# A change to a kernel

A Trainium2 kernel in Tile for eight cores. Each change is traced through the code before it is run; then its result is given, and at the end why.

## The inputs

From the reference program:

~~~python
kernel_name = 'mk_xattn_ffn_d1_seqx_r2_7ed6f2'
~~~

The reference program's inputs, by name, type and shape, before any split over the cores:

~~~text
x: bfloat16 [16, 224, 512]
ctx_1024: bfloat16 [16, 750, 512]
L0_xattn_Wq: bfloat16 [512, 512]
L0_xattn_Wk: bfloat16 [512, 512]
L0_xattn_Wv: bfloat16 [512, 512]
L0_xattn_Wo: bfloat16 [512, 512]
L0_ffn_W_sw: bfloat16 [512, 8]
L0_ffn_b_sw: bfloat16 [8]
L0_ffn_W1: bfloat16 [8, 512, 2048]
L0_ffn_b1: bfloat16 [8, 2048]
L0_ffn_W2: bfloat16 [8, 2048, 512]
L0_ffn_b2: bfloat16 [8, 512]
~~~

## The kernel

This version passes the check below.

~~~python
import concourse.bass as bass
from concourse import masks, mybir
BF = mybir.dt.bfloat16
F32 = mybir.dt.float32
I32 = mybir.dt.int32
U32 = mybir.dt.uint32
ACT = mybir.ActivationFunctionType
ALU = mybir.AluOpType
ENG = mybir.EngineType
R8 = ("core_a", "core_b", "hbm")
D = 512
NB = 2
L = 224
ST = 6
SK = 125
TT = 4
TP = 112
NT = 32
FF = 2048
E = 8
DW = D // 2
ROW = DW + 2
BIG = 8192.0
QN = (128, 128, 128, 64)
GROUPS = [list(range(8))]
def input_shard_spec():
    return {
        "x": (R8, None, None),
        "ctx_1024": (R8, None, None),
        "L0_ffn_W1": (R8, None, None),
        "L0_ffn_b1": (R8, None),
        "L0_ffn_W2": (R8, None, None),
        "L0_ffn_b2": (R8, None),
    }
def kernel(tc, ins, outs):
    nc = tc.nc
    out = outs[0].rearrange("b l d -> (b l) d")
    x = ins["x"].rearrange("b l d -> (b l) d")
    ctx = ins["ctx_1024"].rearrange("b s d -> (b s) d")
    wd = {n: ins["L0_xattn_W" + n] for n in "kqvo"}
    wsw = ins["L0_ffn_W_sw"]
    bsw = ins["L0_ffn_b_sw"]
    w1 = ins["L0_ffn_W1"].rearrange("e d f -> (e d) f")
    b1 = ins["L0_ffn_b1"].rearrange("e f -> (e f)")
    w2 = ins["L0_ffn_W2"].rearrange("e f d -> (e f) d")
    b2 = ins["L0_ffn_b2"]
    xr = nc.dram_tensor("xr", [E, TT, TP, ROW], I32)
    with (
        tc.sbuf_pool(name="const", bufs=1) as cp,
        tc.sbuf_pool(name="work", bufs=3) as wp,
        tc.psum_pool(name="ps_big", bufs=3) as pb,
        tc.psum_pool(name="ps_small", bufs=2) as psm,
    ):
        rcnt = cp.tile([2 * E, E], BF, name="rcnt")
        ridx = cp.tile([128, E, 4], F32, name="ridx")
        idx_all = cp.tile([128, 8, 4], I32, name="idx_all")
        rows_all = [cp.tile([128, QN[q] // 16, D], BF, name="rows_all%d" % q) for q in range(4)]
        with (
            tc.collective(
                replica_groups=GROUPS,
                shared_outs=[xr[:, :, :, :], rcnt[:], ridx[:], idx_all[:]] + [r[:] for r in rows_all],
                sems=9,
            ) as cc,
            tc.manual_schedule(engines={ENG.PE, ENG.Activation, ENG.DVE, ENG.Pool}),
        ):
            _body(tc, nc, cc, cp, wp, pb, psm, out, x, ctx, wd, wsw, bsw, w1, b1, w2, b2, xr, rcnt, ridx, idx_all, rows_all)
def _body(tc, nc, cc, cp, wp, pb, psm, out, x, ctx, wd, wsw, bsw, w1, b1, w2, b2, xr, rcnt, ridx, idx_all, rows_all):
    V, S, P, G = nc.vector, nc.scalar, nc.tensor, nc.gpsimd
    pid = nc.vector.partition_id()
    early_cm = tc.sbuf_pool(name="early", bufs=1)
    ep = early_cm.__enter__()
    w_sb = {n: ep.tile([128, 4, D], BF, name="w_sb_" + n) for n in "kqv"}
    wv_ = {n: wd[n].rearrange("(m p) i -> p m i", p=128) for n in "kqvo"}
    ctx_sb = [ep.tile([SK, ST, D], BF, name="ctx_sb%d" % b, tag="ctx_sb") for b in range(1)]
    ctx_v = ctx.rearrange("(b p t) d -> p b t d", b=NB, t=ST)
    x_sb = cp.tile([TP, TT, D], BF, name="x_sb")
    x_v = x.rearrange("(j p) d -> p j d", p=TP)
    nc.sync.dma_start(out=w_sb["k"][:, 0], in_=wv_["k"][:, 0])
    nc.scalar.dma_start(out=x_sb[:, 0:2], in_=x_v[:, 0:2])
    nc.sync.dma_start(out=ctx_sb[0][:], in_=ctx_v[:, 0])
    nc.scalar.dma_start(out=w_sb["q"][:, 0], in_=wv_["q"][:, 0])
    nc.sync.dma_start(out=w_sb["v"][:], in_=wv_["v"])
    nc.sync.dma_start(out=w_sb["k"][:, 1:], in_=wv_["k"][:, 1:])
    nc.sync.dma_start(out=w_sb["q"][:, 1:], in_=wv_["q"][:, 1:])
    nc.sync.dma_start(out=x_sb[:, 2:4], in_=x_v[:, 2:4])
    wsw_sb = cp.tile([128, 4, E], BF, name="wsw_sb")
    nc.sync.dma_start(out=wsw_sb[:], in_=wsw.rearrange("(k p) e -> p k e", p=128))
    bsw_sb = cp.tile([TP, E], BF, name="bsw_sb")
    nc.sync.dma_start(out=bsw_sb[:], in_=bsw[:].partition_broadcast(TP))
    b1_sb = cp.tile([16, 128], BF, name="b1_sb")
    nc.sync.dma_start(out=b1_sb[:], in_=b1.rearrange("(t p) -> t p", p=128))
    b2_sb = cp.tile([128, D], BF, name="b2_sb")
    nc.sync.dma_start(out=b2_sb[:], in_=b2[0, :].partition_broadcast(128))
    w1_sb = cp.tile([128, 4, FF], BF, name="w1_sb")
    nc.sync.dma_start(out=w1_sb[:], in_=w1.rearrange("(k p) f -> p k f", p=128))
    w2_sb = cp.tile([128, 16, D], BF, name="w2_sb")
    nc.sync.dma_start(out=w2_sb[:], in_=w2.rearrange("(k p) d -> p k d", p=128))
    ident = cp.tile([128, 128], BF, name="ident")
    ones = cp.tile([128, 128], BF, name="ones")
    G.memset(ones[:], 1.0)
    G.affine_select(out=ident[:], in_=ones[:], pattern=[[1, 128]], compare_op=ALU.is_equal, fill=0.0, base=0, channel_multiplier=-1)
    mhalf = cp.tile([128, 1], F32, name="mhalf")
    G.memset(mhalf[:], -0.5)
    tri = cp.tile([128, 128], BF, name="tri")
    G.affine_select(out=tri[:], in_=ones[:], pattern=[[1, 128]], compare_op=ALU.is_ge, fill=0.0, base=0, channel_multiplier=-1)
    warm = cp.tile([1, 1], F32, name="warm")
    S.activation(out=warm[:], in_=mhalf[:1], func=ACT.Sigmoid)
    def late_consts():
        c = {}
        c["iota_e"] = cp.tile([TP, E], U32, name="iota_e")
        G.iota(c["iota_e"][:], pattern=[[1, E]], base=0, channel_multiplier=0)
        c["iota_p"] = cp.tile([TP, 128], BF, name="iota_p")
        G.iota(c["iota_p"][:], pattern=[[1, 128]], base=1, channel_multiplier=0, allow_small_or_imprecise_dtypes=True)
        c["thr"] = cp.tile([TP, 5], F32, name="thr")
        G.iota(c["thr"][:], pattern=[[128, 5]], base=1, channel_multiplier=0, allow_small_or_imprecise_dtypes=True)
        G.memset(c["thr"][:, 4:5], 449.0)
        c["row_p"] = cp.tile([TP, 1], F32, name="row_p")
        G.iota(c["row_p"][:], pattern=[[0, 1]], base=0, channel_multiplier=1, allow_small_or_imprecise_dtypes=True)
        tab = cp.tile([TP, NT], F32, name="tab")
        G.iota(tab[:], pattern=[[TP, NT]], base=TP, channel_multiplier=0, allow_small_or_imprecise_dtypes=True)
        c["row_t"] = cp.tile([TP, TT], F32, name="row_t")
        V.tensor_copy(out=c["row_t"][:], in_=tab[:, bass.ds(pid * TT, TT)])
        low = cp.tile([2 * E, E, TP], BF, name="low")
        G.memset(low[:], 1.0)
        G.affine_select(out=low[:], in_=low[:], pattern=[[2, E], [0, TP]], compare_op=ALU.is_ge, fill=0.0, base=-1, channel_multiplier=-1)
        c["lower"] = cp.tile([2 * E, TP], BF, name="lower")
        V.tensor_copy(out=c["lower"][:], in_=low[:].rearrange("p r m -> p (r m)")[:, bass.ds(pid * TP, TP)])
        c["pick"] = cp.tile([TP, 2, 2], BF, name="pick")
        G.memset(c["pick"][:], 0.0)
        for h in range(2):
            G.memset(c["pick"][:, h, h:h + 1], 1.0)
        for q in range(4):
            G.memset(xg[q][:], 0)
        return c
    xg = [cp.tile([128, ROW], I32, name="xg%d" % q) for q in range(4)]
    bt = cp.tile([TP, 2, E, ROW], I32, name="bt")
    wT = {n: cp.tile([128, 4, D], BF, name="wT_" + n) for n in "kqvo"}
    ctxT = ep.tile([128, 4, NB, ST, SK], BF, name="ctxT")
    xnT = cp.tile([128, 4, TT, TP], BF, name="xnT")
    kT = ep.tile([128, 4, NB, ST, SK], BF, name="kT")
    v_sb = ep.tile([SK, NB, ST, D], BF, name="v_sb")
    qT = cp.tile([128, 4, NB, L], BF, name="qT")
    oT = cp.tile([128, 4, NB, L], BF, name="oT")
    def copy_v(o, i):
        V.tensor_copy(out=o, in_=i)
    def copy_s(o, i):
        S.copy(out=o, in_=i)
    def copy_g(o, i):
        G.tensor_copy(out=o, in_=i)
    def small(shape, dt, name):
        return psm.tile(shape, dt, name=name, tag="small")
    def big(shape, dt, name):
        return pb.tile(shape, dt, name=name, tag="big")
    def transpose_w(n, m, alloc=small, cp_=copy_v):
        ps = alloc([128, 4, 128], BF, "ps_t")
        for i in range(4):
            P.transpose(ps[:, i], w_sb[n][:, m, i * 128:(i + 1) * 128], ident[:])
        cp_(wT[n][:, :, m * 128:(m + 1) * 128], ps[:])
    def transpose_ctx(b, i, alloc=small, cp_=copy_v):
        ps = alloc([128, 6, 128], BF, "ps_t")
        for t in range(ST):
            P.transpose(ps[:, t, :SK], ctx_sb[b][:, t, i * 128:(i + 1) * 128], ident[:SK, :SK])
        cp_(ctxT[:, i, b], ps[:, :, :SK])
    def ln_stats(src, n, nm):
        st = wp.tile([128, 6], F32, name="st_" + nm, tag="st", bufs=4)
        V.bn_stats(out=st[:n], in_=src)
        mv = wp.tile([128, 2], F32, name="mv_" + nm, tag="mv", bufs=4)
        V.bn_aggr(out=mv[:n], in_=st[:n])
        ve = wp.tile([128, 1], F32, name="ve_" + nm, tag="ve", bufs=4)
        V.tensor_scalar(out=ve[:n], in0=mv[:n, 1:2], scalar1=1e-5, scalar2=None, op0=ALU.add)
        rs = wp.tile([128, 1], F32, name="rs_" + nm, tag="rs", bufs=4)
        G.tensor_tensor(out=rs[:n], in0=ve[:n], in1=mhalf[:n], op=ALU.pow)
        return mv, ve, rs
    def transpose_rows(dst, src, n, alloc=small, cp_=copy_v):
        ps = alloc([128, 4, 128], BF, "ps_r")
        for i in range(4):
            P.transpose(ps[:, i, :n], src[:, i * 128:(i + 1) * 128], ident[:n, :n])
        cp_(dst, ps[:, :, :n])
    xln = {}
    def x_stats(j):
        xln[j] = ln_stats(x_sb[:, j], TP, "x")
    def x_norm(j):
        mv, _, rs = xln.pop(j)
        xn = wp.tile([TP, D], BF, name="xn", bufs=2)
        V.tensor_scalar(out=xn[:], in0=x_sb[:, j], scalar1=mv[:TP, 0:1], scalar2=rs[:TP], op0=ALU.subtract, op1=ALU.mult)
        xln[j] = xn
    def x_t(j, alloc=small, cp_=copy_v):
        transpose_rows(xnT[:, :, j, :], xln.pop(j), TP, alloc, cp_)
    def proj_k(b, m, hf, alloc=small, cp_=copy_v):
        ps = alloc([128, 3 * SK], F32, "ps_k")
        for i in range(4):
            P.matmul(ps[:], lhsT=wT["k"][:, i, m * 128:(m + 1) * 128], rhs=ctxT[:, i, b, hf * 3:hf * 3 + 3, :], start=(i == 0), stop=(i == 3))
        cp_(kT[:, m, b, hf * 3:hf * 3 + 3, :], ps[:])
    def proj_v(b, t, alloc=small):
        ps = alloc([SK, D], F32, "ps_v")
        for i in range(4):
            P.matmul(ps[:], lhsT=ctxT[:, i, b, t, :], rhs=wT["v"][:, i, :], start=(i == 0), stop=(i == 3))
        copy_v(v_sb[:, b, t, :], ps[:])
    def proj_q(m, b, alloc=small, cp_=copy_v):
        ps = alloc([128, L], F32, "ps_q")
        for i in range(4):
            P.matmul(ps[:], lhsT=wT["q"][:, i, m * 128:(m + 1) * 128], rhs=xnT[:, i, 2 * b:2 * b + 2, :], start=(i == 0), stop=(i == 3))
        cp_(qT[:, m, b], ps[:])
    pts = {}
    def scores(g):
        b, m, tp = g // 12, (g % 12) // 3, g % 3
        scs = [big([SK, 2, 512], F32, "sc") for _ in range(2)]
        for t2 in range(2):
            for hh in range(4):
                P.matmul(
                    scs[hh // 2][:, hh % 2, t2 * L:(t2 + 1) * L],
                    lhsT=kT[hh * 32:(hh + 1) * 32, m, b, tp * 2 + t2, :],
                    rhs=qT[hh * 32:(hh + 1) * 32, m, b, :],
                    start=True, stop=True,
                )
        pts[g] = []
        for hp in range(2):
            pt = wp.tile([SK, 2, 2, L], BF, name="pt", bufs=12)
            S.activation(out=pt[:].rearrange("p a b l -> p a (b l)"), in_=scs[hp][:, :, :2 * L], func=ACT.Sigmoid, scale=32.0 ** -0.5)
            pts[g].append(pt)
    o_ps = {}
    def av(g):
        b, m, tp = g // 12, (g % 12) // 3, g % 3
        if tp == 0:
            o_ps[0] = small([128, L], F32, "o_ps")
        for t2 in range(2):
            t = tp * 2 + t2
            for hh in range(4):
                P.matmul(
                    o_ps[0][hh * 32:(hh + 1) * 32, :],
                    lhsT=v_sb[:, b, t, m * 128 + hh * 32:m * 128 + (hh + 1) * 32],
                    rhs=pts[g][hh // 2][:, hh % 2, t2, :],
                    start=(t == 0), stop=(t == ST - 1),
                )
        del pts[g]
        if tp == 2:
            copy_v(oT[:, m, b, :], o_ps[0][:])
    x1f = cp.tile([TP, 2, D], F32, name="x1f")
    xrow = cp.tile([TP, TT, ROW], I32, name="xrow")
    onehot = cp.tile([TP, TT, E], BF, name="onehot")
    csum = cp.tile([TP, E], F32, name="csum")
    K = {}
    def router_consts():
        ps = small([TP, E], F32, "ps_c")
        for i in range(4):
            P.matmul(ps[:], lhsT=ones[:, :TP], rhs=wsw_sb[:, i, :], start=(i == 0), stop=(i == 3))
        copy_v(csum[:], ps[:])
    class Half:
        def __init__(self, b):
            self.b = b
            self.x1b = [wp.tile([TP, D], BF, name="x1b", bufs=2) for _ in range(2)]
            self.x1T = [wp.tile([128, 4, TP], BF, name="x1T", bufs=2) for _ in range(2)]
            self.mv = cp.tile([TP, 2, 2], F32, name="mv%d" % b)
            self.st = cp.tile([TP, 2, 6], F32, name="st%d" % b)
            self.x1 = [None, None]
        def wo(self, lh, ps, m0, m1):
            for m in range(m0, m1):
                P.matmul(ps, lhsT=oT[:, m, self.b, lh * TP:(lh + 1) * TP], rhs=wT["o"][:, m, :], start=(m == 0), stop=False)
            if m1 == 4:
                P.matmul(ps, lhsT=ident[:TP, :TP], rhs=x_sb[:, 2 * self.b + lh], start=False, stop=True)
        def stats(self, lh, src):
            V.bn_stats(out=self.st[:, lh], in_=src)
        def scales(self):
            b, mv = self.b, self.mv
            for lh in range(2):
                V.bn_aggr(out=mv[:, lh], in_=self.st[:, lh])
            ve = cp.tile([TP, 2], F32, name="ve%d" % b)
            V.tensor_scalar(out=ve[:], in0=mv[:, :, 1], scalar1=1e-5, scalar2=None, op0=ALU.add)
            self.rs = cp.tile([TP, 2], F32, name="rs%d" % b)
            G.tensor_tensor(out=self.rs[:], in0=ve[:], in1=mhalf[:TP, 0:1].to_broadcast([TP, 2]), op=ALU.pow)
            meta = xrow[:, 2 * b:2 * b + 2, DW:].bitcast(F32)
            V.tensor_copy(out=meta[:, :, 1], in_=mv[:, :, 0])
            t0 = cp.tile([TP, 2, E], F32, name="t0%d" % b)
            V.tensor_tensor(out=t0[:], in0=csum[:].unsqueeze(1).to_broadcast([TP, 2, E]), in1=mv[:, :, 0:1].to_broadcast([TP, 2, E]), op=ALU.mult)
            V.tensor_tensor(out=meta[:, :, 0], in0=ve[:], in1=self.rs[:], op=ALU.mult)
            t1 = cp.tile([TP, 2, E], F32, name="t1%d" % b)
            V.tensor_tensor(out=t1[:], in0=bsw_sb[:].unsqueeze(1).to_broadcast([TP, 2, E]), in1=meta[:, :, 0:1].to_broadcast([TP, 2, E]), op=ALU.mult)
            self.off = cp.tile([TP, 2, E], F32, name="off%d" % b)
            V.tensor_tensor(out=self.off[:], in0=t0[:], in1=t1[:], op=ALU.subtract)
            self.nmr = cp.tile([TP, 2], F32, name="nmr%d" % b)
            V.scalar_tensor_tensor(out=self.nmr[:], in0=mv[:, :, 0], scalar=-1.0, in1=self.rs[:], op0=ALU.mult, op1=ALU.mult)
        def norm(self, lh, src, on_act):
            dst = xrow[:, 2 * self.b + lh, :DW].bitcast(BF)
            if on_act:
                S.activation(out=dst, in_=src, func=ACT.Identity, bias=self.nmr[:, lh:lh + 1], scale=self.rs[:, lh:lh + 1])
            else:
                G.tensor_scalar(out=dst, in0=src, scalar1=self.rs[:, lh:lh + 1], scalar2=self.nmr[:, lh:lh + 1], op0=ALU.mult, op1=ALU.add)
        def transposes(self, lh, alloc, cp_):
            transpose_rows(self.x1T[lh][:], self.x1b[lh], TP, alloc, cp_)
        def logits(self):
            lps = small([TP, 2, E], F32, "lps")
            for lh in range(2):
                for i in range(4):
                    P.matmul(lps[:, lh], lhsT=self.x1T[lh][:, i, :], rhs=wsw_sb[:, i, :], start=(i == 0), stop=(i == 3))
            lg = cp.tile([TP, 2, E], F32, name="lg%d" % self.b)
            V.tensor_tensor(out=lg[:], in0=lps[:], in1=self.off[:], op=ALU.subtract)
            mx = cp.tile([TP, 2, 8], F32, name="mx%d" % self.b)
            ix = cp.tile([TP, 2, 8], U32, name="ix%d" % self.b)
            for lh in range(2):
                V.max(out=mx[:, lh], in_=lg[:, lh])
            for lh in range(2):
                V.max_index(out=ix[:, lh], in_max=mx[:, lh], in_values=lg[:, lh])
            V.tensor_tensor(out=onehot[:, 2 * self.b:2 * self.b + 2], in0=K["iota_e"][:].unsqueeze(1).to_broadcast([TP, 2, E]), in1=ix[:, :, 0:1].to_broadcast([TP, 2, E]), op=ALU.is_equal)
        def send(self, lh):
            j = 2 * self.b + lh
            cc.remote_dma_broadcast_einops(xr[:, j], xrow[:, j], remote_sem=cc.sems[self.b], repeat="R p d -> S R p d")
    halves = [None, None]
    def fin0_a(lh):
        if lh == 0:
            halves[0] = Half(0)
        hf = halves[0]
        ps = small([TP, D], F32, "ps_wo")
        hf.wo(lh, ps[:], 0, 4)
        copy_v(x1f[:, lh], ps[:])
        copy_g(hf.x1b[lh][:], x1f[:, lh])
        hf.stats(lh, x1f[:, lh])
    def fin0_b():
        hf = halves[0]
        hf.scales()
        for lh in range(2):
            hf.norm(lh, x1f[:, lh], False)
            hf.send(lh)
    def baseline_load(h):
        for j in range(2):
            nc.sync.dma_start(out=bt[:, j], in_=xr[:, 2 * h + j].rearrange("c p d -> p c d"))
    def baseline(h, on_act):
        dst = out.rearrange("(c h j p) d -> h j p c d", c=E, h=NB, j=2)[h]
        sp1 = wp.tile([TP, 2, E, 1], F32, name="sp1", bufs=1)
        mt = bt[:, :, :, DW:].bitcast(F32)
        for j in range(2):
            if on_act:
                S.add(sp1[:, j], mt[:, j, :, 0:1], 1.0)
            else:
                V.tensor_scalar(out=sp1[:, j], in0=mt[:, j, :, 0:1], scalar1=1.0, scalar2=None, op0=ALU.add)
            for c in range(E):
                y = bt[:, j, c, :DW].bitcast(BF)
                if on_act:
                    S.activation(out=y, in_=y, func=ACT.Identity, scale=sp1[:, j, c], bias=mt[:, j, c, 1:2])
                else:
                    V.tensor_scalar(out=y, in0=y, scalar1=sp1[:, j, c], scalar2=mt[:, j, c, 1:2], op0=ALU.mult, op1=ALU.add)
                if c % 4 == 3:
                    nc.sync.dma_start(out=dst[j, :, c - 3:c + 1], in_=bt[:, j, c - 3:c + 1, :DW].bitcast(BF))
    transpose_w("k", 0, big)
    x_stats(0)
    x_stats(1)
    x_norm(0)
    x_norm(1)
    transpose_ctx(0, 0, big, copy_s)
    transpose_ctx(0, 1, big, copy_s)
    x_t(0, big, copy_v)
    x_t(1, big, copy_v)
    transpose_ctx(0, 2, big, copy_s)
    transpose_ctx(0, 3, big, copy_v)
    transpose_w("q", 0, big)
    proj_k(0, 0, 0, big, copy_s)
    proj_q(0, 0, big)
    proj_k(0, 0, 1, big, copy_s)
    ctx_sb.append(ep.tile([SK, ST, D], BF, name="ctx_sb1", tag="ctx_sb"))
    nc.sync.dma_start(out=ctx_sb[1][:], in_=ctx_v[:, 1])
    K.update(late_consts())
    def load_wo():
        w_sb["o"] = ep.tile([128, 4, D], BF, name="w_sb_o", tag="w_sb_v")
        nc.sync.dma_start(out=w_sb["o"][:], in_=wv_["o"])
    work = []
    def add(ns, due, f, first=0):
        work.append((ns, due, first, f))
    for m in range(4):
        add(240, 99, lambda m=m: transpose_w("v", m))
    add(0, 99, load_wo)
    for t in range(2):
        add(1050, 99, lambda t=t: proj_v(0, t))
    for m in range(1, 4):
        due = 3 * m - 2
        add(240, due, lambda m=m: transpose_w("k", m))
        add(240, due, lambda m=m: transpose_w("q", m))
        add(770, due, lambda m=m: proj_k(0, m, 0))
        add(460, due, lambda m=m: proj_q(m, 0))
        add(770, due, lambda m=m: proj_k(0, m, 1))
        if m == 1:
            for t in range(2, 6):
                add(1050, 4, lambda t=t: proj_v(0, t))
                if t in (3, 4):
                    add(0, 99, lambda t=t: x_stats(t - 1))
        if m == 2:
            add(0, 99, lambda: x_norm(2))
            add(0, 99, lambda: x_norm(3))
    for i in range(4):
        add(360, 10, lambda i=i: transpose_ctx(1, i))
    for j in (2, 3):
        add(240, 10, lambda j=j: x_t(j))
    for m in range(4):
        due = 10 + 3 * m
        add(770, due, lambda m=m: proj_k(1, m, 0))
        add(460, due, lambda m=m: proj_q(m, 1))
        add(770, due, lambda m=m: proj_k(1, m, 1))
        if m == 0:
            for mm in range(4):
                add(240, 99, lambda mm=mm: transpose_w("o", mm))
            for t in range(6):
                add(1050, 99, lambda t=t: proj_v(1, t))
            add(60, 99, router_consts)
        if m == 1:
            for lh in range(2):
                add(1300, 99, lambda lh=lh: fin0_a(lh), first=15)
        if m == 2:
            add(0, 99, fin0_b)
            for lh in range(2):
                add(240, 99, lambda lh=lh: halves[0].transposes(lh, small, copy_v))
            add(200, 99, lambda: halves[0].logits())
    n_slots = 24
    todo = []
    for g in range(n_slots):
        scores(g)
        todo.append(g)
        if g >= 5:
            if len(todo) > 3:
                for _ in range(3):
                    av(todo.pop(0))
        left = sum(w[0] for w in work)
        budget = left / max(1, n_slots - 1 - g)
        used = 0
        while work and (work[0][1] <= g or used < budget) and work[0][2] <= g:
            ns, due, first, f = work.pop(0)
            f()
            used += ns
    while work:
        work.pop(0)[3]()
    cc.wait_inc(cc.sems[0], 32, acquire=[xr[:, 0:2]])
    baseline_load(0)
    h1 = halves[1] = Half(1)
    wps = big([TP, 2, 512], F32, "wps")
    while len(todo) > 3:
        av(todo.pop(0))
    for lh in range(2):
        h1.wo(lh, wps[:, lh], 0, 3)
    for q in todo:
        av(q)
    for lh in range(2):
        h1.wo(lh, wps[:, lh], 3, 4)
    S.activation(out=warm[:], in_=mhalf[:1], func=ACT.Gelu)
    early_cm.__exit__(None, None, None)
    late_cm = tc.sbuf_pool(name="late", bufs=2, reuse_waits="tile")
    lp = late_cm.__enter__()
    for lh in range(2):
        copy_s(h1.x1b[lh][:], wps[:, lh])
        h1.stats(lh, wps[:, lh])
    for lh in range(2):
        h1.transposes(lh, big, copy_v)
    h1.scales()
    h1.logits()
    for lh in range(2):
        h1.norm(lh, wps[:, lh], True)
    cnt_ps = small([2, E], F32, "cnt_ps")
    for j in range(TT):
        P.matmul(cnt_ps[:], lhsT=K["pick"][:, j // 2, :], rhs=onehot[:, j, :], start=(j == 0), stop=(j == TT - 1))
    cnt = cp.tile([2, E], BF, name="cnt")
    copy_v(cnt[:], cnt_ps[:])
    cc.remote_dma_broadcast_einops(rcnt[:], cnt[:], remote_sem=cc.sems[2], repeat="R h e -> S (R h) e")
    h1.send(0)
    h1.send(1)
    cps = small([TP, TT, E], F32, "cps")
    P.matmul(cps[:], lhsT=tri[:TP, :TP], rhs=onehot[:], start=True, stop=False)
    for j in range(1, TT):
        P.matmul(cps[:, j:, :], lhsT=ones[:TP, :TP], rhs=onehot[:, j - 1:j, :].to_broadcast([TP, TT - j, E]), start=False, stop=False)
    cc.wait_inc(cc.sems[2], 16, acquire=[rcnt[:]])
    P.matmul(cps[:], lhsT=K["lower"][:], rhs=rcnt[:].unsqueeze(1).to_broadcast([2 * E, TT, E]), start=False, stop=True)
    u = cp.tile([TP, TT, E], F32, name="u")
    V.tensor_tensor(out=u[:], in0=cps[:], in1=onehot[:], op=ALU.mult)
    pos = cp.tile([TP, TT], F32, name="pos")
    V.tensor_reduce(out=pos[:], in_=u[:], axis=mybir.AxisListType.X, op=ALU.add)
    ge = cp.tile([TP, TT, 5], F32, name="ge")
    V.tensor_tensor(out=ge[:], in0=pos[:].unsqueeze(2).to_broadcast([TP, TT, 5]), in1=K["thr"][:].unsqueeze(1).to_broadcast([TP, TT, 5]), op=ALU.is_ge)
    nq = cp.tile([TP, TT], F32, name="nq")
    V.tensor_reduce(out=nq[:], in_=ge[:, :, 1:4], axis=mybir.AxisListType.X, op=ALU.add)
    mk = cp.tile([TP, TT, 4], BF, name="mk")
    V.tensor_tensor(out=mk[:], in0=ge[:, :, 0:4], in1=ge[:, :, 1:5], op=ALU.subtract)
    pr = cp.tile([TP, TT], F32, name="pr")
    V.scalar_tensor_tensor(out=pr[:], in0=nq[:], scalar=-128.0, in1=pos[:], op0=ALU.mult, op1=ALU.add)
    rh = cp.tile([TP, TT, E, 4], BF, name="rh")
    G.tensor_tensor(out=rh[:], in0=onehot[:].unsqueeze(3).to_broadcast([TP, TT, E, 4]), in1=mk[:].unsqueeze(2).to_broadcast([TP, TT, E, 4]), op=ALU.mult)
    ips = small([128, E, 4], F32, "ips")
    for j in range(TT):
        for k in range(2):
            oh = lp.tile([TP, 128], BF, name="oh", bufs=8)
            V.tensor_scalar(out=oh[:], in0=K["iota_p"][:], scalar1=pr[:, j:j + 1], scalar2=(K["row_p"][:] if k else K["row_t"][:, j:j + 1]), op0=ALU.is_equal, op1=ALU.mult)
            P.matmul(ips[:], lhsT=oh[:], rhs=rh[:, j], start=(j + k == 0), stop=(j == TT - 1 and k == 1))
    midx = cp.tile([128, E, 4], F32, name="midx")
    copy_v(midx[:], ips[:])
    cc.remote_dma_broadcast_einops(ridx[:], midx[:], remote_sem=cc.sems[3], rearrange="R p S q -> S p R q")
    cc.wait_inc(cc.sems[3], 16, acquire=[ridx[:]])
    ia = cp.tile([128, 4], F32, name="ia")
    V.tensor_reduce(out=ia[:], in_=ridx[:].rearrange("p r q -> p q r"), axis=mybir.AxisListType.X, op=ALU.add)
    idx = cp.tile([128, 4], I32, name="idx")
    V.tensor_scalar(out=idx[:], in0=ia[:], scalar1=-float(TP), scalar2=None, op0=ALU.add)
    cc.wait_inc(cc.sems[1], 32, acquire=[xr[:, 2:4]])
    baseline(0, True)
    xr_rows = xr.rearrange("c j p d -> (c j p) d")
    for q in range(4):
        n = QN[q]
        G.indirect_dma_start(
            out=xg[q][:n], out_offset=None, in_=xr_rows,
            in_offset=bass.IndirectOffsetOnAxis(ap=idx[:n, q:q + 1].bitcast(U32), axis=0),
            bounds_check=E * TT * TP - 1, oob_is_err=False,
        )
    cc.remote_dma_broadcast_einops(idx_all[:], idx[:], remote_sem=cc.sems[4], repeat="R (i p) q -> S (R p) i q", sizes={"p": 16})
    cc.wait_inc(cc.sems[4], 16, acquire=[idx_all[:]])
    b1T = cp.tile([128, 16], F32, name="b1T")
    b1ps = small([128, 16], BF, "b1ps")
    P.transpose(b1ps[:], b1_sb[:], ident[:16, :16])
    copy_v(b1T[:], b1ps[:])
    hTs, x1g = {}, {}
    gTs = {}
    def ffn_pre(q):
        n = QN[q]
        gT = lp.tile([128, 4, 128], BF, name="gT")
        transpose_rows(gT[:, :, :n], xg[q][:n, :DW].bitcast(BF), n)
        gTs[q] = gT
        mt = xg[q][:, DW:].bitcast(F32)
        xq = lp.tile([128, D], F32, name="xq")
        V.tensor_scalar(out=xq[:n], in0=xg[q][:n, :DW].bitcast(BF), scalar1=mt[:n, 0:1], scalar2=mt[:n, 1:2], op0=ALU.mult, op1=ALU.add)
        V.tensor_tensor(out=xq[:n], in0=xq[:n], in1=b2_sb[:n], op=ALU.add)
        x1g[q] = xq
    def ffn_in(q):
        n = QN[q]
        gT = gTs[q]
        hT = lp.tile([128, 16, 128], BF, name="hT")
        for f in range(16):
            ps = big([128, 128], F32, "ps_h")
            for i in range(4):
                P.matmul(ps[:, :n], lhsT=w1_sb[:, i, f * 128:(f + 1) * 128], rhs=gT[:, i, :n], start=(i == 0), stop=(i == 3))
            S.activation(out=hT[:, f, :n], in_=ps[:, :n], func=ACT.Gelu, bias=b1T[:, f:f + 1])
        hTs[q] = hT
    def ffn_out(q):
        n = QN[q]
        ps = small([128, D], F32, "ps_y")
        for f in range(16):
            P.matmul(ps[:n], lhsT=hTs[q][:, f, :n], rhs=w2_sb[:, f, :], start=(f == 0), stop=(f == 15))
        yq = lp.tile([128, D], BF, name="yq", bufs=4)
        V.tensor_tensor(out=yq[:n], in0=ps[:n], in1=x1g[q][:n], op=ALU.add)
        cc.remote_dma_broadcast_einops(rows_all[q][:], yq[:n], remote_sem=cc.sems[5 + q], repeat="R (i p) d -> S (R p) i d", sizes={"p": 16})
    def arrived(q):
        cc.wait_inc(cc.sems[5 + q], 16, acquire=[rows_all[q][:]])
    def scatter(q):
        for i in range(QN[q] // 16):
            ins_ = G.indirect_dma_start(
                out=out, out_offset=bass.IndirectOffsetOnAxis(ap=idx_all[:, i, q:q + 1].bitcast(U32), axis=0),
                in_=rows_all[q][:, i, :], in_offset=None,
                bounds_check=E * TT * TP - 1, oob_is_err=False,
            )
            if scattered:
                tc.declare_no_dep(ins_.ins, group="scatter", reason="scattered rows are disjoint")
            tc.add_to_no_dep_group("scatter", ins_.ins)
            scattered.append(ins_)
    scattered = []
    baseline_load(1)
    ffn_pre(0)
    for q in range(4):
        ffn_in(q)
        if q < 3:
            ffn_pre(q + 1)
        if q == 0:
            baseline(1, False)
        ffn_out(q)
        arrived(q)
        scatter(q)
    late_cm.__exit__(None, None, None)
~~~

## The check

Each version is built for the chip and then run in the instruction-level simulator with its race detector on. The run must end, and the outputs must be finite and agree with the reference within bounds. A version can fail by a data race, a semaphore race, a deadlock, NaN or inf, wrong values, a read of memory that it has not written, or a refusal by the build. The simulator fills memory that was never written with NaN and refuses most reads of bytes that still belong to an earlier tile. Tile gives a tile its slot at its first write; tiles of one tag take their slots in the order in which the code first writes them, while other ready work may be reordered; a deadlock over slots is found when the kernel is built. The race detector takes semaphore waits and drains, with what follows from them, as order. Queue order serves between TensorE's matmuls and transposes, except in the row-tile case below; on another engine it does not order a compute instruction's write after an earlier compute instruction's read, whatever the distance. It also counts as data races, when nothing orders them, two engines on one PSUM bank and 32-partition quadrant, reads included; two matmuls from different row tiles of one tiling mode into one bank and quadrant; and two Pool instructions in which different Q7 cores both read or both write the same 16 partitions, the cores being counted from each operand's start partition. A wait on an engine's compute instruction covers its earlier compute instructions. Most reads of SBUF or PSUM bytes last written under another tensor's name are refused, padding included.

## Change 1, to the kernel above

~~~diff
--- before.py
+++ after.py
@@ -109,11 +109,10 @@
         c = {}
         c["iota_e"] = cp.tile([TP, E], U32, name="iota_e")
         G.iota(c["iota_e"][:], pattern=[[1, E]], base=0, channel_multiplier=0)
-        c["iota_p"] = cp.tile([TP, 128], BF, name="iota_p")
-        G.iota(c["iota_p"][:], pattern=[[1, 128]], base=1, channel_multiplier=0, allow_small_or_imprecise_dtypes=True)
-        c["thr"] = cp.tile([TP, 5], F32, name="thr")
-        G.iota(c["thr"][:], pattern=[[128, 5]], base=1, channel_multiplier=0, allow_small_or_imprecise_dtypes=True)
-        G.memset(c["thr"][:, 4:5], 449.0)
+        c["iota_s"] = cp.tile([TP, 448], BF, name="iota_s")
+        G.iota(c["iota_s"][:], pattern=[[1, 448]], base=-224, channel_multiplier=0, allow_small_or_imprecise_dtypes=True)
+        c["zero"] = cp.tile([128, 64], BF, name="zero")
+        G.memset(c["zero"][:], 0.0)
         c["row_p"] = cp.tile([TP, 1], F32, name="row_p")
         G.iota(c["row_p"][:], pattern=[[0, 1]], base=0, channel_multiplier=1, allow_small_or_imprecise_dtypes=True)
         tab = cp.tile([TP, NT], F32, name="tab")
@@ -219,10 +218,10 @@
             S.activation(out=pt[:].rearrange("p a b l -> p a (b l)"), in_=scs[hp][:, :, :2 * L], func=ACT.Sigmoid, scale=32.0 ** -0.5)
             pts[g].append(pt)
     o_ps = {}
-    def av(g):
+    def av(g, alloc=small):
         b, m, tp = g // 12, (g % 12) // 3, g % 3
         if tp == 0:
-            o_ps[0] = small([128, L], F32, "o_ps")
+            o_ps[0] = alloc([128, L], F32, "o_ps")
         for t2 in range(2):
             t = tp * 2 + t2
             for hh in range(4):
@@ -254,25 +253,27 @@
             self.st = cp.tile([TP, 2, 6], F32, name="st%d" % b)
             self.x1 = [None, None]
         def wo(self, lh, ps, m0, m1):
+            if m0 == 0:
+                P.matmul(ps, lhsT=ident[:TP, :TP], rhs=x_sb[:, 2 * self.b + lh], start=True, stop=False)
             for m in range(m0, m1):
-                P.matmul(ps, lhsT=oT[:, m, self.b, lh * TP:(lh + 1) * TP], rhs=wT["o"][:, m, :], start=(m == 0), stop=False)
-            if m1 == 4:
-                P.matmul(ps, lhsT=ident[:TP, :TP], rhs=x_sb[:, 2 * self.b + lh], start=False, stop=True)
+                P.matmul(ps, lhsT=oT[:, m, self.b, lh * TP:(lh + 1) * TP], rhs=wT["o"][:, m, :], start=False, stop=(m == 3))
         def stats(self, lh, src):
             V.bn_stats(out=self.st[:, lh], in_=src)
-        def scales(self):
+        def scales_a(self):
             b, mv = self.b, self.mv
             for lh in range(2):
                 V.bn_aggr(out=mv[:, lh], in_=self.st[:, lh])
-            ve = cp.tile([TP, 2], F32, name="ve%d" % b)
-            V.tensor_scalar(out=ve[:], in0=mv[:, :, 1], scalar1=1e-5, scalar2=None, op0=ALU.add)
+            self.ve = cp.tile([TP, 2], F32, name="ve%d" % b)
+            V.tensor_scalar(out=self.ve[:], in0=mv[:, :, 1], scalar1=1e-5, scalar2=None, op0=ALU.add)
             self.rs = cp.tile([TP, 2], F32, name="rs%d" % b)
-            G.tensor_tensor(out=self.rs[:], in0=ve[:], in1=mhalf[:TP, 0:1].to_broadcast([TP, 2]), op=ALU.pow)
+            G.tensor_tensor(out=self.rs[:], in0=self.ve[:], in1=mhalf[:TP, 0:1].to_broadcast([TP, 2]), op=ALU.pow)
+        def scales_b(self):
+            b, mv = self.b, self.mv
             meta = xrow[:, 2 * b:2 * b + 2, DW:].bitcast(F32)
             V.tensor_copy(out=meta[:, :, 1], in_=mv[:, :, 0])
             t0 = cp.tile([TP, 2, E], F32, name="t0%d" % b)
             V.tensor_tensor(out=t0[:], in0=csum[:].unsqueeze(1).to_broadcast([TP, 2, E]), in1=mv[:, :, 0:1].to_broadcast([TP, 2, E]), op=ALU.mult)
-            V.tensor_tensor(out=meta[:, :, 0], in0=ve[:], in1=self.rs[:], op=ALU.mult)
+            V.tensor_tensor(out=meta[:, :, 0], in0=self.ve[:], in1=self.rs[:], op=ALU.mult)
             t1 = cp.tile([TP, 2, E], F32, name="t1%d" % b)
             V.tensor_tensor(out=t1[:], in0=bsw_sb[:].unsqueeze(1).to_broadcast([TP, 2, E]), in1=meta[:, :, 0:1].to_broadcast([TP, 2, E]), op=ALU.mult)
             self.off = cp.tile([TP, 2, E], F32, name="off%d" % b)
@@ -287,8 +288,8 @@
                 G.tensor_scalar(out=dst, in0=src, scalar1=self.rs[:, lh:lh + 1], scalar2=self.nmr[:, lh:lh + 1], op0=ALU.mult, op1=ALU.add)
         def transposes(self, lh, alloc, cp_):
             transpose_rows(self.x1T[lh][:], self.x1b[lh], TP, alloc, cp_)
-        def logits(self):
-            lps = small([TP, 2, E], F32, "lps")
+        def logits(self, alloc=small):
+            lps = alloc([TP, 2, E], F32, "lps")
             for lh in range(2):
                 for i in range(4):
                     P.matmul(lps[:, lh], lhsT=self.x1T[lh][:, i, :], rhs=wsw_sb[:, i, :], start=(i == 0), stop=(i == 3))
@@ -316,30 +317,30 @@
         hf.stats(lh, x1f[:, lh])
     def fin0_b():
         hf = halves[0]
-        hf.scales()
+        hf.scales_a()
+        hf.scales_b()
         for lh in range(2):
             hf.norm(lh, x1f[:, lh], False)
             hf.send(lh)
     def baseline_load(h):
         for j in range(2):
             nc.sync.dma_start(out=bt[:, j], in_=xr[:, 2 * h + j].rearrange("c p d -> p c d"))
-    def baseline(h, on_act):
+    def baseline(h, eng):
         dst = out.rearrange("(c h j p) d -> h j p c d", c=E, h=NB, j=2)[h]
         sp1 = wp.tile([TP, 2, E, 1], F32, name="sp1", bufs=1)
         mt = bt[:, :, :, DW:].bitcast(F32)
         for j in range(2):
-            if on_act:
-                S.add(sp1[:, j], mt[:, j, :, 0:1], 1.0)
-            else:
-                V.tensor_scalar(out=sp1[:, j], in0=mt[:, j, :, 0:1], scalar1=1.0, scalar2=None, op0=ALU.add)
+            eng.tensor_scalar(out=sp1[:, j], in0=mt[:, j, :, 0:1], scalar1=1.0, scalar2=1.0, op0=ALU.mult, op1=ALU.add)
             for c in range(E):
                 y = bt[:, j, c, :DW].bitcast(BF)
-                if on_act:
-                    S.activation(out=y, in_=y, func=ACT.Identity, scale=sp1[:, j, c], bias=mt[:, j, c, 1:2])
-                else:
-                    V.tensor_scalar(out=y, in0=y, scalar1=sp1[:, j, c], scalar2=mt[:, j, c, 1:2], op0=ALU.mult, op1=ALU.add)
+                eng.tensor_scalar(out=y, in0=y, scalar1=sp1[:, j, c], scalar2=mt[:, j, c, 1:2], op0=ALU.mult, op1=ALU.add)
                 if c % 4 == 3:
                     nc.sync.dma_start(out=dst[j, :, c - 3:c + 1], in_=bt[:, j, c - 3:c + 1, :DW].bitcast(BF))
+    def warm_pe(n):
+        ps = big([128, D], F32, "ps_warm")
+        for _ in range(n):
+            P.matmul(ps[:], lhsT=ones[:], rhs=ones[:].unsqueeze(1).to_broadcast([128, 4, 128]), start=True, stop=True)
+    warm_pe(6)
     transpose_w("k", 0, big)
     x_stats(0)
     x_stats(1)
@@ -399,58 +400,59 @@
             for t in range(6):
                 add(1050, 99, lambda t=t: proj_v(1, t))
             add(60, 99, router_consts)
-        if m == 1:
             for lh in range(2):
                 add(1300, 99, lambda lh=lh: fin0_a(lh), first=15)
+            add(0, 99, fin0_b, first=15)
         if m == 2:
-            add(0, 99, fin0_b)
             for lh in range(2):
                 add(240, 99, lambda lh=lh: halves[0].transposes(lh, small, copy_v))
             add(200, 99, lambda: halves[0].logits())
+            add(0, 99, lambda: (cc.wait_inc(cc.sems[0], 32, acquire=[xr[:, 0:2]]), baseline_load(0), baseline(0, G)))
     n_slots = 24
     todo = []
+    h1 = Half(1)
     for g in range(n_slots):
+        if g == n_slots - 1:
+            while todo[0] < 21:
+                av(todo.pop(0))
+            wps = [small([TP, 512], F32, "wps") for _ in range(2)]
+            for lh in range(2):
+                h1.wo(lh, wps[lh][:], 0, 3)
         scores(g)
         todo.append(g)
-        if g >= 5:
-            if len(todo) > 3:
-                for _ in range(3):
-                    av(todo.pop(0))
+        if g == n_slots - 1:
+            break
+        if g >= 5 and len(todo) > 3:
+            for _ in range(3):
+                av(todo.pop(0))
         left = sum(w[0] for w in work)
-        budget = left / max(1, n_slots - 1 - g)
+        budget = left / max(1, n_slots - 2 - g)
         used = 0
-        while work and (work[0][1] <= g or used < budget) and work[0][2] <= g:
+        while work and (g == n_slots - 2 or work[0][1] <= g or used < budget) and work[0][2] <= g:
             ns, due, first, f = work.pop(0)
             f()
             used += ns
-    while work:
-        work.pop(0)[3]()
-    cc.wait_inc(cc.sems[0], 32, acquire=[xr[:, 0:2]])
-    baseline_load(0)
-    h1 = halves[1] = Half(1)
-    wps = big([TP, 2, 512], F32, "wps")
-    while len(todo) > 3:
-        av(todo.pop(0))
+    assert not work
+    warm_pe(4)
+    for q in todo:
+        av(q, big)
     for lh in range(2):
-        h1.wo(lh, wps[:, lh], 0, 3)
-    for q in todo:
-        av(q)
-    for lh in range(2):
-        h1.wo(lh, wps[:, lh], 3, 4)
+        h1.wo(lh, wps[lh][:], 3, 4)
     S.activation(out=warm[:], in_=mhalf[:1], func=ACT.Gelu)
     early_cm.__exit__(None, None, None)
     late_cm = tc.sbuf_pool(name="late", bufs=2, reuse_waits="tile")
     lp = late_cm.__enter__()
     for lh in range(2):
-        copy_s(h1.x1b[lh][:], wps[:, lh])
-        h1.stats(lh, wps[:, lh])
+        copy_s(h1.x1b[lh][:], wps[lh][:])
+        h1.stats(lh, wps[lh][:])
+    h1.scales_a()
     for lh in range(2):
         h1.transposes(lh, big, copy_v)
-    h1.scales()
-    h1.logits()
+    h1.scales_b()
+    h1.logits(big)
     for lh in range(2):
-        h1.norm(lh, wps[:, lh], True)
-    cnt_ps = small([2, E], F32, "cnt_ps")
+        h1.norm(lh, wps[lh][:], True)
+    cnt_ps = big([2, E], F32, "cnt_ps")
     for j in range(TT):
         P.matmul(cnt_ps[:], lhsT=K["pick"][:, j // 2, :], rhs=onehot[:, j, :], start=(j == 0), stop=(j == TT - 1))
     cnt = cp.tile([2, E], BF, name="cnt")
@@ -458,34 +460,32 @@
     cc.remote_dma_broadcast_einops(rcnt[:], cnt[:], remote_sem=cc.sems[2], repeat="R h e -> S (R h) e")
     h1.send(0)
     h1.send(1)
-    cps = small([TP, TT, E], F32, "cps")
+    cps = big([TP, TT, E], F32, "cps")
     P.matmul(cps[:], lhsT=tri[:TP, :TP], rhs=onehot[:], start=True, stop=False)
     for j in range(1, TT):
         P.matmul(cps[:, j:, :], lhsT=ones[:TP, :TP], rhs=onehot[:, j - 1:j, :].to_broadcast([TP, TT - j, E]), start=False, stop=False)
     cc.wait_inc(cc.sems[2], 16, acquire=[rcnt[:]])
     P.matmul(cps[:], lhsT=K["lower"][:], rhs=rcnt[:].unsqueeze(1).to_broadcast([2 * E, TT, E]), start=False, stop=True)
+    rh = cp.tile([TP, TT, 2, E], BF, name="rh")
+    G.tensor_tensor(out=rh[:, :, 0], in0=onehot[:], in1=K["row_t"][:].unsqueeze(2).to_broadcast([TP, TT, E]), op=ALU.mult)
+    G.tensor_tensor(out=rh[:, :, 1], in0=onehot[:], in1=K["row_p"][:].unsqueeze(2).to_broadcast([TP, TT, E]), op=ALU.mult)
+    ips = big([128, 4, 2, E], F32, "ips")
+    P.matmul(ips[:], lhsT=ones[:], rhs=K["zero"][:], start=True, stop=False)
     u = cp.tile([TP, TT, E], F32, name="u")
-    V.tensor_tensor(out=u[:], in0=cps[:], in1=onehot[:], op=ALU.mult)
+    V.scalar_tensor_tensor(out=u[:], in0=cps[:], scalar=-225.0, in1=onehot[:], op0=ALU.add, op1=ALU.mult)
     pos = cp.tile([TP, TT], F32, name="pos")
     V.tensor_reduce(out=pos[:], in_=u[:], axis=mybir.AxisListType.X, op=ALU.add)
-    ge = cp.tile([TP, TT, 5], F32, name="ge")
-    V.tensor_tensor(out=ge[:], in0=pos[:].unsqueeze(2).to_broadcast([TP, TT, 5]), in1=K["thr"][:].unsqueeze(1).to_broadcast([TP, TT, 5]), op=ALU.is_ge)
-    nq = cp.tile([TP, TT], F32, name="nq")
-    V.tensor_reduce(out=nq[:], in_=ge[:, :, 1:4], axis=mybir.AxisListType.X, op=ALU.add)
-    mk = cp.tile([TP, TT, 4], BF, name="mk")
-    V.tensor_tensor(out=mk[:], in0=ge[:, :, 0:4], in1=ge[:, :, 1:5], op=ALU.subtract)
-    pr = cp.tile([TP, TT], F32, name="pr")
-    V.scalar_tensor_tensor(out=pr[:], in0=nq[:], scalar=-128.0, in1=pos[:], op0=ALU.mult, op1=ALU.add)
-    rh = cp.tile([TP, TT, E, 4], BF, name="rh")
-    G.tensor_tensor(out=rh[:], in0=onehot[:].unsqueeze(3).to_broadcast([TP, TT, E, 4]), in1=mk[:].unsqueeze(2).to_broadcast([TP, TT, E, 4]), op=ALU.mult)
-    ips = small([128, E, 4], F32, "ips")
     for j in range(TT):
-        for k in range(2):
-            oh = lp.tile([TP, 128], BF, name="oh", bufs=8)
-            V.tensor_scalar(out=oh[:], in0=K["iota_p"][:], scalar1=pr[:, j:j + 1], scalar2=(K["row_p"][:] if k else K["row_t"][:, j:j + 1]), op0=ALU.is_equal, op1=ALU.mult)
-            P.matmul(ips[:], lhsT=oh[:], rhs=rh[:, j], start=(j + k == 0), stop=(j == TT - 1 and k == 1))
+        oh = lp.tile([TP, 448], BF, name="oh", bufs=4)
+        V.tensor_scalar(out=oh[:], in0=K["iota_s"][:], scalar1=pos[:, j:j + 1], scalar2=None, op0=ALU.is_equal)
+        for q in range(4):
+            n = QN[q]
+            P.matmul(ips[:n, q], lhsT=oh[:, 128 * q:128 * q + n], rhs=rh[:, j], start=False, stop=(j == TT - 1 and q == 3))
+    mhi = cp.tile([128, 4, E], F32, name="mhi")
+    V.tensor_copy(out=mhi[:], in_=ips[:, :, 0])
     midx = cp.tile([128, E, 4], F32, name="midx")
-    copy_v(midx[:], ips[:])
+    V.tensor_tensor(out=midx[:].rearrange("p e q -> p q e"), in0=ips[:, :, 1], in1=mhi[:], op=ALU.add)
+    warm_pe(8)
     cc.remote_dma_broadcast_einops(ridx[:], midx[:], remote_sem=cc.sems[3], rearrange="R p S q -> S p R q")
     cc.wait_inc(cc.sems[3], 16, acquire=[ridx[:]])
     ia = cp.tile([128, 4], F32, name="ia")
@@ -493,7 +493,6 @@
     idx = cp.tile([128, 4], I32, name="idx")
     V.tensor_scalar(out=idx[:], in0=ia[:], scalar1=-float(TP), scalar2=None, op0=ALU.add)
     cc.wait_inc(cc.sems[1], 32, acquire=[xr[:, 2:4]])
-    baseline(0, True)
     xr_rows = xr.rearrange("c j p d -> (c j p) d")
     for q in range(4):
         n = QN[q]
@@ -533,10 +532,17 @@
     def ffn_out(q):
         n = QN[q]
         ps = small([128, D], F32, "ps_y")
-        for f in range(16):
-            P.matmul(ps[:n], lhsT=hTs[q][:, f, :n], rhs=w2_sb[:, f, :], start=(f == 0), stop=(f == 15))
         yq = lp.tile([128, D], BF, name="yq", bufs=4)
-        V.tensor_tensor(out=yq[:n], in0=ps[:n], in1=x1g[q][:n], op=ALU.add)
+        if n == 64:
+            for f in range(16):
+                for c in range(2):
+                    P.matmul(ps[64 * c:64 * c + 64, :256], lhsT=hTs[q][:, f, :n], rhs=w2_sb[:, f, 256 * c:256 * c + 256], start=(f == 0), stop=(f == 15))
+            for c in range(2):
+                V.tensor_tensor(out=yq[:n, 256 * c:256 * c + 256], in0=ps[64 * c:64 * c + 64, :256], in1=x1g[q][:n, 256 * c:256 * c + 256], op=ALU.add)
+        else:
+            for f in range(16):
+                P.matmul(ps[:n], lhsT=hTs[q][:, f, :n], rhs=w2_sb[:, f, :], start=(f == 0), stop=(f == 15))
+            V.tensor_tensor(out=yq[:n], in0=ps[:n], in1=x1g[q][:n], op=ALU.add)
         cc.remote_dma_broadcast_einops(rows_all[q][:], yq[:n], remote_sem=cc.sems[5 + q], repeat="R (i p) d -> S (R p) i d", sizes={"p": 16})
     def arrived(q):
         cc.wait_inc(cc.sems[5 + q], 16, acquire=[rows_all[q][:]])
@@ -559,7 +565,7 @@
         if q < 3:
             ffn_pre(q + 1)
         if q == 0:
-            baseline(1, False)
+            baseline(1, V)
         ffn_out(q)
         arrived(q)
         scatter(q)
~~~

### Trace

1. The diff in order.
 - `late_consts`: `iota_p` and `thr` go; `iota_s` [112, 448] bf16 and `zero` [128, 64] bf16 come.
 - `av` gains `alloc`.
 - `wo` puts the `ident` matmul first, with `start=True`.
 - `scales` splits into `scales_a` and `scales_b`; `logits` gains `alloc`.
 - `baseline` takes an engine; `warm_pe` uses the big tag.
 - Work list: both `fin0_a` items and `fin0_b`, all `first=15`, move into the `m == 0` block; baseline 0 joins the list under `m == 2`.
 - Slot loop: `wps` becomes two small tiles before `scores(23)`; the list must be empty after g=22.
 - Tail: small becomes big for `lps`, `cnt_ps`, `cps` and `ips`.
 - Routing: `rh`, `ips`, `oh`, `midx` rewritten.
 - `ffn_out`: column split for n=64.

2. `iota_s` runs over -224..223, all exact in bf16. `u` is (cps - 225) times the one-hot, so positions 1..448 become -224..223. `oh[:, 128*q:128*q+n]` with q=3, n=64 is columns 384..447, inside 448. `row_t` is 112 times 1..32, that is 16·7·k with 7k at most 224, so bf16 holds it; `row_p` is 0..111. The products in `rh` are exact.

3. Is `ips` complete before its read? The zero matmul (K=128, `ones` by `zero`) covers 128 partitions by 64 columns with `start=True`. Later matmuls add with `start=False`, and partitions 64..127 of q=3 keep 0. The bits are per quadrant and column, and all have been set, so adding is right. `mhi` reads one PSUM operand; `midx` reads one PSUM and one SBUF operand, within the limit of one PSUM input. Closed, as far as the sums go.

4. `wo`: for m0=0 the `ident` matmul starts the group, and m=3 stops it. The call with m0=3 skips the start. Each `wps` tile has its own bank, so no start clears another group's bits.

5. PSUM slots near g=23. The `av` pops happen at g=5, 6, 9, 12, 15, 18 and 21, so `todo` is [21, 22] when g=23 begins and the `while` does nothing. `wps` holds both small slots; `av(21, big)` takes its `o_ps` from big, which has three slots; `lps`, `cnt_ps`, `cps` and `ips` also use big. `b1ps` needs small only after the `norm` calls have read `wps`. No cycle appears.

6. `baseline(0, G)`: the Pool operands are SBUF only and start at partition 0, so each core keeps to its own 16 partitions across these instructions. `sp1` is fp32 [112, 1] per use. The wait for 32 on `sems[0]` follows this core's own `fin0_b` in the list, and no core's sends depend on that wait. Closed.

7. `ffn_out` for q=3: outputs at partitions 0..63 and 64..127 of one bank are separate quadrants, and both column tiles use all 128 rows, so each `start=True` clears only its own half. The VectorE add reads PSUM from partition 64 and one SBUF input from 0; with a single SBUF input the quadrant rule is not met.

8. Now the list order. After the change the second `for m in range(4)` appends, for m=0: `proj_k(1,0,0)`, `proj_q(0,1)`, `proj_k(1,0,1)` (due 10), four `transpose_w("o", mm)`, six `proj_v(1, t)`, `router_consts`, then `fin0_a(0)`, `fin0_a(1)` and `fin0_b`, the last three with `first=15`. Only after these come m=1's `proj_k(1,1,0)`, `proj_q(1,1)`, `proj_k(1,1,1)` with due 10+3·1 = 13. In the version before, `fin0_a` stood behind those three.

9. Can an item with due 13 pass the held items? The loop is `while work and (g == n_slots - 2 or work[0][1] <= g or used < budget) and work[0][2] <= g:` followed by `work.pop(0)`. Only the head is tested. At g=13 and g=14 the head is `fin0_a(0)` or something before it. For `fin0_a(0)`, `work[0][2]` is 15, so 15 <= 14 is false and the loop ends whatever the budget. Hence m=1's projections cannot be emitted in slots 0..14.

10. Does g=15 emit them in time? Within a trip `scores(g)` comes first, then `av`, then the work loop. For g=15: b = 15//12 = 1, m = (15%12)//3 = 1, tp = 0. `scores(15)` reads `kT[hh*32:(hh+1)*32, 1, 1, 0..1, :]` and `qT[hh*32:(hh+1)*32, 1, 1, :]`. The writers are `cp_(kT[:, m, b, hf*3:hf*3+3, :], ps[:])` with m=1, b=1, hf=0 and `cp_(qT[:, m, b], ps[:])` with m=1, b=1. Both are issued at the earliest in the work loop of g=15, after the read.

11. Could other lines have filled those bytes? The direct calls before the loop are `proj_k(0,0,0)`, `proj_q(0,0)` and `proj_k(0,0,1)`. Emitted list items before slot 15 write b=0 for m=1..3 and b=1 for m=0. No memset touches `kT` or `qT`. Each is one tile of its own name in a single-slot pool, allocated once. So plane m=1, b=1 has no writer under that name at the read.

12. Can Tile reorder the later write in front? PE, Activation, DVE and Pool are under `manual_schedule`. Dependences follow the order of issue, so the later copies into `kT` and `qT` are writes after a read: they are made to wait for `scores(15)`, not the reverse. The order is the same on every core and every schedule.

13. What does the read meet? The bytes were never written, so the simulator holds NaN there, and the matmul of slot 15 takes them as stationary and moving operands. If the read itself passed, NaN would run through the Sigmoid into `pt`, `oT` and `wps`. The read of unwritten memory comes first, NaN downstream second.

14. Remaining places briefly. `fin0_a` at g>=15 needs `oT` of b=0, finished by the pops at g=12. `assert not work` holds, since g=22 drains everything and every `first` is at most 15. `h1 = Half(1)` is built before `Half(0)`, but slots go by first write, and `fin0_a` writes `x1b` before the tail does.

15. Weighing: PSUM slots and the column split close on their lines. The moved `first=15` items block the due-13 projections at the list's head, and `scores(15)` then reads `kT` and `qT` planes without a writer, certainly and early. The forecast is a failure by a read of memory never written; the nearest alternative is the same fault reported as NaN.

Verdict before the run: it reads memory that it has not written, or goes out of bounds (chance of passing: 4 in 100).

### Result

The version read memory that it had not written, or went out of bounds.

~~~text
concourse.bass_interp.WorkerFailure: Worker process crashed during simulation: 1 (exit code 1), 2 (exit code 1), 3 (exit code 1), 4 (exit code 1), 5 (exit code 1), 6 (exit code 1), 7 (exit code 1), 8 (exit code 1)
Worker 1 raised RuntimeError: Attempt to read data for sbuf tensor kT_169 (id: 40) accessed memory that's uninitialized
(The other workers' errors are in this exception's `raised`, and on stderr.)
~~~

## Why change 1 failed

Another version passed the same check. Against the failing version:

~~~diff
--- before.py
+++ after.py
@@ -400,6 +400,7 @@
             for t in range(6):
                 add(1050, 99, lambda t=t: proj_v(1, t))
             add(60, 99, router_consts)
+        if m == 1:
             for lh in range(2):
                 add(1300, 99, lambda lh=lh: fin0_a(lh), first=15)
             add(0, 99, fin0_b, first=15)
@@ -480,7 +481,8 @@
         V.tensor_scalar(out=oh[:], in0=K["iota_s"][:], scalar1=pos[:, j:j + 1], scalar2=None, op0=ALU.is_equal)
         for q in range(4):
             n = QN[q]
-            P.matmul(ips[:n, q], lhsT=oh[:, 128 * q:128 * q + n], rhs=rh[:, j], start=False, stop=(j == TT - 1 and q == 3))
+            P.matmul(ips[:n, q], lhsT=oh[:, 128 * q:128 * q + n], rhs=rh[:, j], start=False, stop=False)
+    P.matmul(ips[:], lhsT=ones[:], rhs=K["zero"][:], start=False, stop=True)
     mhi = cp.tile([128, 4, E], F32, name="mhi")
     V.tensor_copy(out=mhi[:], in_=ips[:, :, 0])
     midx = cp.tile([128, E, 4], F32, name="midx")
~~~

The rule is from the check: most reads of memory never written are refused, a matmul's operands among them. The message names `kT_169`, not the plane; likely it is m=1, b=1, read at slot 15.

The work loop tests only the head of the list: `and work[0][2] <= g`. The change moved both `fin0_a` items and `fin0_b`, all `first=15`, into the m=0 block, ahead of m=1's `proj_k(1, m, 0)`, `proj_q(m, 1)` and `proj_k(1, m, 1)`. While g is at most 14, 15 <= g is false, so these three cannot be popped, whatever their due of 13. In trip 15 `scores(g)` runs before the work loop. With b = 15//12 = 1 and m = 3//3 = 1 it takes `kT[..., 1, 1, ...]` as `lhsT`. The only writer of that plane is `proj_k` for b=1, m=1, emitted later.

The line `if m == 1:` in the first hunk puts the gated items behind those three again, as in the original passing kernel. The gate no longer blocks them and the budget can emit them before slot 15. That cures the order and does not merely silence the check.

A chip would be harmed: by the code, the matmul would use whatever bytes lay in `kT` and `qT`, and the right values arrive afterwards.

The trace in hindsight. The forecast was right, by the real cause. Steps 8 to 10 decided it: the head-only gate and `scores(15)` before the work loop.

Step 6 is false in "no core's sends depend on that wait". The half-0 sends do not, but `h1.send` does: `baseline(0, G)` waits for data acquired on `sems[0]`, and `scales_a`'s `G.tensor_tensor` for half 1 stands behind it on Pool's FIFO queue; `norm` and `send` need that result. No cycle follows, since `sems[0]` counts only half-0 sends, so the step's closing stands.

The result settles step 13: the read is refused before NaN is seen. It bears out step 5's "No cycle appears" too, since a deadlock over slots is found at the build and this version reached the simulator. It does not settle steps 3 and 7 as a whole, whose code lies after the failing read.

To carry over. When gated items move within a work list whose loop tests only the head, check which ungated items now stand behind them and whether a consumer called before the loop in that same trip needs their output.
